# A change to a kernel

A Trainium2 kernel in Tile. Each change is traced through the code before it is run; then its result is given, and at the end why.

## The kernel

This version passes the check below.

~~~python
import math
from contextlib import ExitStack
import concourse.bass as bass
import concourse.tile as tile
from concourse import mybir
from concourse.bass import ts
from concourse.masks import make_identity, make_upper_triangular
from concourse._compat import with_exitstack
F32 = mybir.dt.float32
AF = mybir.ActivationFunctionType
ALU = mybir.AluOpType
AX = mybir.AxisListType
PSUM = bass.MemoryType.PSUM
P = 128
HEADS = 16
DH = 64
NE = 8
LN_EPS = 1e-5
CAP = 4096
@with_exitstack
def kernel_body(
    ctx: ExitStack,
    tc: tile.TileContext,
    x: bass.AP,
    cx: bass.AP,
    wq: bass.AP,
    wk: bass.AP,
    wv: bass.AP,
    wo: bass.AP,
    bo: bass.AP,
    wg: bass.AP,
    bg: bass.AP,
    w1: bass.AP,
    b1: bass.AP,
    w2: bass.AP,
    b2: bass.AP,
    gamma: bass.AP,
    beta: bass.AP,
    out: bass.AP,
):
    nc = tc.nc
    NB, S, D = x.shape
    DC = cx.shape[2]
    INNER = wq.shape[1]
    HID = w1.shape[2]
    TB = 4
    NBLK = NB // TB
    TOK = TB * S
    KD = D // P
    CK = 96
    KC = DC // CK
    NHP = HEADS // 2
    NHC = HID // P
    HALF = INNER // 2
    NTOK = NB * S
    NFULL = (2 * NTOK - NE * 255 + 255) // 256
    NPART = (2 * NTOK - NFULL * 256) // P + NE - 1
    OLD = NBLK // 2
    EARLY = (2 * OLD * TOK - NE) // 256 + NE
    AHEAD = 6
    assert AHEAD <= (2 * OLD * TOK - NE * 255 + 255) // 256
    SLOTS = 12 * CAP
    const = ctx.enter_context(tc.tile_pool(name="const", bufs=1))
    keep = ctx.enter_context(tc.tile_pool(name="keep", bufs=1))
    ident = const.tile([P, P], F32, name="ident")
    make_identity(nc, ident)
    mhalf = const.tile([P, TB], F32, name="mhalf")
    nc.gpsimd.memset(mhalf, -0.5)
    euler = const.tile([P, TB], F32, name="euler")
    nc.gpsimd.memset(euler, math.e)
    rev = const.tile([P, NE], F32, name="rev")
    nc.gpsimd.iota(
        rev, pattern=[[-1, NE]], base=NE, channel_multiplier=0, allow_small_or_imprecise_dtypes=True
    )
    U32 = mybir.dt.int32
    lower = const.tile([P, P], F32, name="lower")
    make_upper_triangular(nc, lower, val=1.0, diag=False)
    ones = const.tile([P, P], F32, name="ones")
    nc.gpsimd.memset(ones, 1.0)
    ebase = const.tile([P, NE], F32, name="ebase")
    nc.gpsimd.iota(
        ebase, pattern=[[CAP, NE]], base=0, channel_multiplier=0, allow_small_or_imprecise_dtypes=True
    )
    tokid = const.tile([P, NB], U32, name="tokid")
    nc.gpsimd.iota(tokid, pattern=[[S, NB]], base=0, channel_multiplier=1)
    spare = const.tile([P, P, 2], U32, name="spare")
    nc.gpsimd.memset(spare, 0)
    nc.gpsimd.iota(spare[:, :, 0], pattern=[[1, P]], base=NTOK, channel_multiplier=0)
    zrow = const.tile([P, D], F32, name="zrow")
    nc.gpsimd.memset(zrow, 0.0)
    dram = ctx.enter_context(tc.tile_pool(name="dram", bufs=1, space=bass.MemoryType.DRAM))
    slots = dram.tile([SLOTS, 2], U32, name="slots")
    xrows = dram.tile([NTOK + P, D], F32, name="xrows")
    total = dram.tile([NTOK + P, D], F32, name="total")
    BW = NHC + D
    biases = dram.tile([NE, P, BW], F32, name="biases")
    def block(t, blk):
        return t[blk * TOK : (blk + 1) * TOK, :].rearrange("(t s) d -> s t d", s=S)
    DATA = mybir.DependencyInfo(mybir.DependencyClass.Sync, mybir.DependencyReason.DATA)
    placed, prefill = [], []
    def place_slots(at, info):
        s = nc.gpsimd.indirect_dma_start(
            out=slots, out_offset=bass.IndirectOffsetOnAxis(ap=at, axis=0), in_=info, in_offset=None
        )
        nc.gpsimd.memset(apart, 0.0)
        for p in placed:
            tc.declare_no_dep(s.ins, p.ins, reason="rows of their own")
        tc.add_manual_dep(s.ins, prefill[0].ins.name, DATA, reason="spare tokens first")
        placed.append(s)
    xres = [keep.tile([P, TB, D], F32, name=f"xres{i}", tag=f"xres{i}") for i in range(NBLK)]
    apart = keep.tile([1, 1], F32, name="apart")
    taken = keep.tile([P, NE], F32, name="taken")
    taken_old = keep.tile([P, NE], F32, name="taken_old")
    nc.gpsimd.memset(taken, 0.0)
    def tile_stats(pool, src, mv, t):
        st = pool.tile([P, 6], F32, name="bnst", tag="bnst")
        nc.vector.bn_stats(st, src[:, t, :])
        nc.vector.bn_aggr(mv[:, t, :], st)
    def deviation(pool, mv, rstd):
        ve = pool.tile([P, TB], F32, name="ve", tag="ve")
        nc.vector.tensor_scalar_add(ve, mv[:, :, 1], LN_EPS)
        nc.gpsimd.tensor_tensor(rstd, ve, mhalf, ALU.pow)
    def layer_stats(pool, src, mv, rstd):
        for t in range(TB):
            tile_stats(pool, src, mv, t)
        deviation(pool, mv, rstd)
    ET = mybir.EngineType
    aw = ctx.enter_context(tc.tile_pool(name="aw", bufs=1))
    a2 = ctx.enter_context(tc.tile_pool(name="a2", bufs=2))
    a4 = ctx.enter_context(tc.tile_pool(name="a4", bufs=4))
    sm = ctx.enter_context(tc.tile_pool(name="sm", bufs=2))
    tp = ctx.enter_context(tc.tile_pool(name="tp", bufs=1))
    f3 = ctx.enter_context(tc.tile_pool(name="f3", bufs=3))
    fs = ctx.enter_context(tc.tile_pool(name="fs", bufs=4))
    ps = ctx.enter_context(tc.tile_pool(name="ps", bufs=8, space=PSUM))
    def bank(name):
        return ps.tile([P, TB, P], F32, name=name, tag="bank")
    def flat(t):
        return t.rearrange("p t s -> p (t s)")
    NG = 2 * NE
    NRUN = NFULL + NPART
    WHO, ROWS, WEIGHTS = 6, 4, 2
    def steps(n, by, name, base=0):
        t = tp.tile([P, n], F32, name=name)
        nc.gpsimd.iota(
            t, pattern=[[by, n]], base=base, channel_multiplier=0, allow_small_or_imprecise_dtypes=True
        )
        return t
    upto = tp.tile([P, NG, NG], F32, name="upto")
    nc.gpsimd.memset(upto, 1.0)
    nc.gpsimd.affine_select(
        out=upto, in_=upto, pattern=[[1, NG], [-1, NG]], compare_op=ALU.is_ge, fill=0.0, base=0, channel_multiplier=0
    )
    region = tp.tile([P, 2, NE], F32, name="region")
    nc.gpsimd.iota(
        region, pattern=[[0, 2], [CAP, NE]], base=0, channel_multiplier=0, allow_small_or_imprecise_dtypes=True
    )
    starts = steps(CAP // 256, 256, "starts")
    by256 = steps(CAP // 256, 256, "by256", 256)
    by128 = steps(CAP // P, P, "by128")
    indices = steps(max(NFULL, NPART), 1, "indices")
    def at_rows(t, n, e):
        return t.unsqueeze(1).to_broadcast([P, n, e])
    def at_cols(t, n, e):
        return t.unsqueeze(2).to_broadcast([P, n, e])
    def new(n, name, size=None):
        return tp.tile([P, size or n], F32, name=name, tag=f"t_{name}")[:, :n]
    def pair(name):
        return tp.tile([P, 2, NE], F32, name=name, tag=f"t_{name}")
    def line(t):
        return t.rearrange("p c e -> p (c e)")
    def how_many(x, marks, op, name):
        n = marks.shape[1]
        hit = tp.tile([P, NE, n], F32, name=f"{name}_hit", tag=f"t_hit{n}")
        nc.vector.tensor_tensor(hit, at_cols(x, NE, n), at_rows(marks, NE, n), op)
        r = new(NE, name)
        nc.vector.tensor_reduce(r, hit, AX.X, ALU.add)
        return r
    def spans(x, g):
        m = tp.tile([P, g, g], F32, name="spans", tag=f"t_spans{g}")
        nc.vector.tensor_tensor(m, upto[:, :g, :g], at_rows(x, g, g), ALU.mult)
        ends = new(g, f"ends{g}")
        nc.vector.tensor_reduce(ends, m, AX.X, ALU.add)
        begins = new(g, f"begins{g}")
        nc.vector.tensor_tensor(begins, ends, x, ALU.subtract)
        return begins, ends
    def fill(rows, g, begins, ends, add, size):
        n = rows.shape[1]
        idx = indices[:, :n]
        over = tp.tile([P, n, g], F32, name="over", tag=f"t_over{n}")
        nc.vector.tensor_tensor(over, at_rows(ends, n, g), at_cols(idx, n, g), ALU.is_le)
        its = new(n, f"its{n}")
        nc.vector.tensor_reduce(its, over, AX.X, ALU.add)
        mine = tp.tile([P, n, g], F32, name="mine", tag=f"t_mine{n}")
        nc.vector.tensor_tensor(mine, at_rows(begins, n, g), at_cols(idx, n, g), ALU.is_le)
        nc.vector.tensor_tensor(mine, mine, over, ALU.subtract)
        nc.vector.tensor_tensor(mine, mine, at_rows(add, n, g), ALU.mult)
        base = new(n, f"base{n}")
        nc.vector.tensor_reduce(base, mine, AX.X, ALU.add)
        nc.vector.scalar_tensor_tensor(rows, idx, float(size), base, ALU.mult, ALU.add)
        return its
    def full_runs(count, old, table, used):
        n = table.shape[1]
        whole = how_many(count, by256, ALU.is_ge, "whole")
        each = pair("each")
        nc.vector.tensor_tensor(each[:, 0, :], old, whole, ALU.min)
        nc.vector.tensor_tensor(each[:, 0, :], each[:, 0, :], used, ALU.subtract)
        nc.vector.tensor_tensor(whole, whole, used, ALU.subtract)
        nc.vector.tensor_tensor(each[:, 1, :], whole, each[:, 0, :], ALU.subtract)
        begins, ends = spans(line(each), NG)
        add = pair("add")
        nc.vector.scalar_tensor_tensor(line(add), begins, -256.0, line(region), ALU.mult, ALU.add)
        nc.vector.scalar_tensor_tensor(add[:, 1, :], each[:, 0, :], 256.0, add[:, 1, :], ALU.mult, ALU.add)
        for c in range(2):
            nc.vector.scalar_tensor_tensor(add[:, c, :], used, 256.0, add[:, c, :], ALU.mult, ALU.add)
        yield
        its = fill(table[:, :, 0], NG, begins, ends, line(add), 256)
        second = new(n, f"second{n}")
        nc.vector.tensor_scalar(second, its, float(NE), -float(NE), ALU.is_ge, ALU.mult)
        nc.vector.tensor_tensor(table[:, :, 1], its, second, ALU.add)
        took = pair("took")
        nc.vector.tensor_scalar(line(took), begins, -1.0, float(n), ALU.mult, ALU.add)
        nc.vector.tensor_scalar_max(line(took), line(took), 0.0)
        nc.vector.tensor_tensor(line(took), line(took), line(each), ALU.min)
        now = new(NE, "used")
        nc.vector.tensor_tensor(now, took[:, 0, :], took[:, 1, :], ALU.add)
        nc.vector.tensor_tensor(now, now, used, ALU.add)
        yield
        return now
    def counted(parts):
        pc = flat(bank("pcount"))
        counts = pair("counts")
        for c, t in enumerate(parts):
            nc.tensor.matmul(pc[:, ts(c, NE)], lhsT=ones, rhs=t, start=True, stop=True)
        n = len(parts) * NE
        nc.vector.tensor_copy(line(counts)[:, :n], pc[:, :n])
        return counts
    tables = []
    def done(table):
        t = tp.tile([P, table.shape[1], 2], U32, name="tabi", tag=f"t_tabi{len(tables)}")
        nc.vector.tensor_copy(t, table)
        tables.append(t)
    NREST = NFULL - AHEAD
    order = [(0, i, 2) for i in range(AHEAD)]
    longs = [(1, i, 2) for i in range(EARLY - AHEAD)]
    shorts = [(1, NREST + i, 1) for i in range(NPART)]
    while shorts:
        order.append(shorts.pop(0))
        if len(shorts) > len(longs):
            order.append(shorts.pop(0))
        if longs:
            order.append(longs.pop(0))
    order += longs
    order += [(1, i, 2) for i in range(EARLY - AHEAD, NREST)]
    old = tp.tile([P, NE], F32, name="old")
    def first_runs(result):
        count = counted((taken_old,))[:, 0, :]
        nc.vector.tensor_copy(old, how_many(count, starts, ALU.is_gt, "old_now"))
        yield
        whole = how_many(count, by256, ALU.is_ge, "whole")
        begins, ends = spans(whole, NE)
        add = new(NE, "add128")
        nc.vector.scalar_tensor_tensor(add, begins, -256.0, ebase, ALU.mult, ALU.add)
        yield
        table = tp.tile([P, AHEAD, 2], F32, name="table0")
        its = fill(table[:, :, 0], NE, begins, ends, add, 256)
        yield
        nc.vector.tensor_copy(table[:, :, 1], its)
        used = new(NE, "now")
        nc.vector.tensor_scalar(used, begins, -1.0, float(AHEAD), ALU.mult, ALU.add)
        nc.vector.tensor_scalar_max(used, used, 0.0)
        nc.vector.tensor_tensor(used, used, whole, ALU.min)
        done(table)
        result.append(used)
        yield
    def all_runs(used):
        count = counted((taken,))[:, 0, :]
        table = tp.tile([P, NRUN - AHEAD, 2], F32, name="table1")
        used = yield from full_runs(count, old, table[:, :NREST, :], used)
        left = new(NE, "left")
        nc.vector.scalar_tensor_tensor(left, used, -256.0, count, ALU.mult, ALU.add)
        part = how_many(left, by128, ALU.is_gt, "part")
        begins, ends = spans(part, NE)
        add = new(NE, "add128")
        nc.vector.scalar_tensor_tensor(add, begins, -float(P), ebase, ALU.mult, ALU.add)
        nc.vector.scalar_tensor_tensor(add, used, 256.0, add, ALU.mult, ALU.add)
        rows = table[:, NREST:, :]
        its = fill(rows[:, :, 0], NE, begins, ends, add, P)
        none = new(NPART, "none")
        nc.vector.tensor_scalar(none, its, float(NE), float(NE * CAP), ALU.is_ge, ALU.mult)
        nc.vector.tensor_tensor(rows[:, :, 0], rows[:, :, 0], none, ALU.add)
        nc.vector.tensor_scalar_min(rows[:, :, 1], its, float(NE - 1))
        done(table)
        yield
    whos, weights, rows_of, turned, hiddens = {}, {}, {}, {}, {}
    def fetch_who(m):
        k, i, nt = order[m]
        row = nc.sync.value_load(tables[k][0:1, i, 0:1], min_val=0, max_val=SLOTS - 256)
        who = f3.tile([P, nt, 2], U32, name=f"who{m}", tag="who", bufs=10)
        got = nc.sync.dma_start(
            out=who, in_=slots[bass.ds(row, nt * P), :].rearrange("(t p) c -> p t c", p=P)
        )
        while placed:
            tc.add_manual_dep(got.ins, placed.pop().ins.name, DATA, reason="all slots are placed")
        whos[m] = who
    def fetch_weights(m):
        k, i, nt = order[m]
        e = nc.sync.value_load(tables[k][0:1, i, 1:2], min_val=0, max_val=NE - 1)
        if m % 3 == 1:
            w1t = a2.tile([P, KD, HID], F32, name=f"w1_{m}", tag="v")
            w2t = a2.tile([P, NHC, D], F32, name=f"w2_{m}", tag="v")
        else:
            both = a2.tile([P, 2, KD * HID], F32, name=f"w_{m}", tag="oT")
            w1t = both[:, 0, :].rearrange("p (k h) -> p k h", k=KD)
            w2t = both[:, 1, :].rearrange("p (c d) -> p c d", c=NHC)
        nc.sync.dma_start(out=w1t, in_=w1[bass.ds(e, 1)].rearrange("o (k p) h -> p (o k) h", p=P))
        bt = f3.tile([P, BW], F32, name=f"b_{m}", tag="b")
        nc.sync.dma_start(out=bt, in_=biases[bass.ds(e, 1)].rearrange("o p f -> (o p) f"))
        nc.sync.dma_start(out=w2t, in_=w2[bass.ds(e, 1)].rearrange("o (k p) d -> p (o k) d", p=P))
        weights[m] = w1t, bt, w2t
    def reach(rows, m):
        return rows[: OLD * TOK, :] if m < AHEAD else rows
    def fetch_rows(m):
        nt = order[m][2]
        if m < 2:
            if m == 0:
                rows_of["pair"] = a2.tile([P, 2, nt, D], F32, name="xg_pair", tag="xnT")
            xg = rows_of["pair"][:, m]
        else:
            xg = a4.tile([P, nt, D], F32, name=f"xg{m}", tag=("pr", "prT")[m % 2])
        for t in range(nt):
            nc.gpsimd.indirect_dma_start(
                out=xg[:, t, :],
                out_offset=None,
                in_=reach(xrows, m),
                in_offset=bass.IndirectOffsetOnAxis(ap=whos[m][:, t, 0:1], axis=0),
            )
        rows_of[m] = xg
    def turn(m):
        nt, xg = order[m][2], rows_of.pop(m)
        px = flat(bank("px"))
        for k in range(KD):
            for t in range(nt):
                j = k * nt + t
                nc.tensor.transpose(px[:, ts(j, P)], xg[:, t, ts(k, P)], ident)
        xT = a2.tile([P, KD, nt * P], F32, name=f"xT{m}", tag="kT")
        nc.vector.tensor_copy(xT.rearrange("p k s -> p (k s)"), px[:, : KD * nt * P])
        turned[m] = xT
    def hidden(m, then=None, at=0):
        nt, xT = order[m][2], turned.pop(m)
        w1t, bt, w2t = weights[m]
        tag, half = ("ctx", "cT")[m % 2], NHC // 2
        hT = [a2.tile([P, half, nt * P], F32, name=f"hT{m}_{i}", tag=tag) for i in range(2)]
        for c in range(NHC):
            ph = flat(bank("ph"))
            for k in range(KD):
                nc.tensor.matmul(
                    ph[:, : nt * P], lhsT=w1t[:, k, ts(c, P)], rhs=xT[:, k, :], start=(k == 0), stop=(k == KD - 1)
                )
            nc.scalar.activation(hT[c // half][:, c % half, :], ph[:, : nt * P], AF.Gelu, bias=bt[:, c : c + 1])
            if c == at and then is not None:
                then()
        hiddens[m] = hT
    added, early = [], []
    def outputs(m, then=None):
        nt, who, hT = order[m][2], whos.pop(m), hiddens.pop(m)
        mine = []
        w1t, bt, w2t = weights.pop(m)
        for t in range(nt):
            py = flat(bank("py"))
            for c in range(NHC):
                nc.tensor.matmul(
                    py[:, :D],
                    lhsT=hT[c // (NHC // 2)][:, c % (NHC // 2), ts(t, P)],
                    rhs=w2t[:, c, :],
                    start=(c == 0),
                    stop=(c == NHC - 1),
                )
            y = f3.tile([P, D], F32, name=f"y{m}_{t}", tag="y")
            nc.vector.tensor_tensor(y, py[:, :D], bt[:, NHC:], ALU.add)
            nc.vector.tensor_scalar(y, y, who[:, t, 1:2].bitcast(F32), None, ALU.mult)
            if t > 0:
                nc.gpsimd.memset(apart, 0.0)
            add = nc.gpsimd.indirect_dma_start(
                out=reach(total, m),
                out_offset=bass.IndirectOffsetOnAxis(ap=who[:, t, 0:1], axis=0),
                in_=y,
                in_offset=None,
                compute_op=ALU.add,
            )
            for other in mine:
                tc.declare_no_dep(add.ins, other.ins, reason="tokens of their own")
            for other in added:
                tc.add_manual_dep(add.ins, other.ins.name, DATA, reason="the run before")
            if m >= NRUN - 2:
                for other in early:
                    tc.declare_no_dep(add.ins, other.ins, reason="no tokens of the first blocks")
            mine.append(add)
            if t == 0 and then is not None:
                then()
        added[:] = mine
    NQ = NHP // 2
    KL = DC - P
    ctx.enter_context(tc.manual_schedule(engines={ET.PE, ET.DVE, ET.Activation, ET.Pool, ET.SP}))
    ctxs = {}
    def load_ctx(blk):
        t = a2.tile([P, TB, 2 * P], F32, name=f"ctx{blk}", tag="ctx")
        src = cx[ts(blk, TB)].rearrange("b s d -> s b d")
        nc.sync.dma_start(out=t[:, :, :DC], in_=src)
        nc.sync.dma_start(out=t[:, :, DC:], in_=src[:, :, P:])
        ctxs[blk] = t
    def load_x(blk):
        nc.sync.dma_start(out=xres[blk], in_=x[ts(blk, TB)].rearrange("b s d -> s b d"))
    wkm = aw.tile([P, INNER], F32, name="wkm")
    wkl = aw.tile([P, NQ, P], F32, name="wkl")
    wvm = aw.tile([P, INNER], F32, name="wvm")
    wvl = aw.tile([P, INNER], F32, name="wvl")
    wq_sb = aw.tile([P, KD, INNER], F32, name="wq_sb")
    wo_sb = aw.tile([P, NHP, D], F32, name="wo_sb")
    GW = P // TB
    wg_sb = aw.tile([P, KD, GW], F32, name="wg_sb")
    bo_sb = aw.tile([P, D], F32, name="bo_sb")
    bg_sb = aw.tile([P, NE], F32, name="bg_sb")
    first, second = slice(0, HALF), slice(HALF, INNER)
    wqr = wq.rearrange("(k p) i -> p k i", p=P)
    wkr = wk[P:, :].rearrange("p (q c i) -> c p q i", c=2, i=P)
    def load_wv(half, queue):
        for j in range(2):
            queue.dma_start(out=wvl[ts(j, KL), half], in_=wv[P:, half])
        queue.dma_start(out=wvm[:, half], in_=wv[:P, half])
    load_ctx(0)
    for j in range(2):
        nc.scalar.dma_start(out=wkl[ts(j, KL)], in_=wkr[j])
    nc.scalar.dma_start(out=wkm[:, first], in_=wk[:P, first])
    load_wv(first, nc.scalar)
    load_x(0)
    nc.sync.dma_start(out=wq_sb[:, :, first], in_=wqr[:, :, first])
    load_wv(second, nc.sync)
    nc.sync.dma_start(out=wkm[:, second], in_=wk[:P, second])
    nc.sync.dma_start(out=wq_sb[:, :, second], in_=wqr[:, :, second])
    load_x(1)
    load_ctx(1)
    nc.sync.dma_start(out=bo_sb, in_=bo.partition_broadcast(P))
    nc.sync.dma_start(out=wo_sb, in_=wo.rearrange("(k p) d -> p k d", p=P))
    nc.gpsimd.memset(wg_sb, 0.0)
    nc.sync.dma_start(out=wg_sb[:, :, :NE], in_=wg.rearrange("(k p) e -> p k e", p=P))
    nc.sync.dma_start(out=bg_sb, in_=bg.partition_broadcast(P))
    prefill.append(nc.sync.dma_start(
        out=slots.rearrange("(p r k) c -> p r k c", p=P, k=P),
        in_=spare.unsqueeze(1).to_broadcast([P, SLOTS // P // P, P, 2]),
    ))
    nc.sync.dma_start(out=xrows[NTOK:, :], in_=zrow)
    nc.sync.dma_start(out=total[NTOK:, :], in_=zrow)
    for blk in range(2, NBLK):
        load_x(blk)
    ball = a2.tile([P, NE, BW], F32, name="ball", tag="oT")
    brows = tp.tile([NE * NHC, P], F32, name="brows")
    nc.sync.dma_start(out=brows, in_=b1.rearrange("e (c p) -> (e c) p", p=P))
    nc.sync.dma_start(out=ball[:, :, NHC:], in_=b2.partition_broadcast(P))
    def biases_table():
        pb = flat(bank("pb"))
        nc.tensor.transpose(pb[:, : NE * NHC], brows, ident[: NE * NHC, : NE * NHC])
        nc.vector.tensor_copy(ball[:, :, :NHC], pb[:, : NE * NHC].rearrange("p (e c) -> p e c", c=NHC))
        nc.sync.dma_start(out=biases.rearrange("e p f -> p e f"), in_=ball)
    cTs, xnTs = {}, {}
    def turn_context(blk):
        c = ctxs.pop(blk)
        cT = a2.tile([P, 2, TOK], F32, name=f"cT{blk}", tag="cT")
        for k in range(2):
            pt = bank(f"ptc{k}")
            for t in range(TB):
                nc.tensor.transpose(pt[:, t, :], c[:, t, ts(k, P)], ident)
            if blk == 0:
                nc.vector.tensor_copy(cT[:, k, :], flat(pt))
            else:
                nc.scalar.copy(cT[:, k, :], flat(pt))
        cTs[blk] = cT
        if blk + 2 < NBLK:
            load_ctx(blk + 2)
    def normalise(src, mv, rstd, dst):
        for t in range(TB):
            nc.vector.tensor_scalar(
                dst[:, t, :], src[:, t, :], mv[:, t, 0:1], rstd[:, t : t + 1], ALU.subtract, ALU.mult
            )
    def turn_rows(rows, dst):
        for k in range(KD):
            pt = bank(f"ptx{k}")
            for t in range(TB):
                nc.tensor.transpose(pt[:, t, :], rows[:, t, ts(k, P)], ident)
            nc.vector.tensor_copy(dst[:, k, :], flat(pt))
    normed, stats = {}, {}
    def stats_x(blk):
        mv = sm.tile([P, TB, 2], F32, name=f"mv{blk}", tag="mv")
        rstd = sm.tile([P, TB], F32, name=f"rstd{blk}", tag="rstd")
        layer_stats(sm, xres[blk], mv, rstd)
        stats[blk] = mv, rstd
    def norm_x(blk):
        mv, rstd = stats.pop(blk)
        xn = a2.tile([P, TB, D], F32, name=f"xn{blk}", tag="rows")
        normalise(xres[blk], mv, rstd, xn)
        normed[blk] = xn
    def add_bias(blk):
        nc.vector.tensor_tensor(
            xres[blk], xres[blk], bo_sb.unsqueeze(1).to_broadcast([P, TB, D]), ALU.add
        )
    def turn_x(blk):
        xnT = a2.tile([P, KD, TOK], F32, name=f"xnT{blk}", tag="xnT")
        turn_rows(normed.pop(blk), xnT)
        xnTs[blk] = xnT
    pks, pvs, vals, kTs, qTs = {}, {}, {}, {}, {}
    def keys_rest(j):
        blk, q = divmod(j, NQ)
        pks[j] = [flat(bank(f"pk{c}")) for c in range(2)]
        for c in range(2):
            r = ts(c, KL)
            nc.tensor.matmul(pks[j][c], lhsT=wkl[r, q, :], rhs=cTs[blk][r, 1, :], start=True, stop=False)
    def keys(j):
        blk, q = divmod(j, NQ)
        kT = a2.tile([P, 2, TOK], F32, name=f"kT{j}", tag="kT")
        for c, pk in enumerate(pks.pop(j)):
            nc.tensor.matmul(
                pk, lhsT=wkm[:, ts(2 * q + c, P)], rhs=cTs[blk][:, 0, :], start=False, stop=True
            )
            nc.vector.tensor_copy(kT[:, c, :], pk)
        kTs[j] = kT
    def values_rest(blk, half, i):
        pvs[blk, half, i] = [flat(bank(f"pv{c}")) for c in range(2)]
        for c in range(2):
            r = ts(c, KL)
            nc.tensor.matmul(
                pvs[blk, half, i][c],
                lhsT=cTs[blk][r, 1, ts(2 * i + c, S)],
                rhs=wvl[r, ts(half, HALF)],
                start=True,
                stop=False,
            )
    def values(blk, half, i):
        if i == 0:
            vals[blk, half] = a2.tile([P, TB, HALF], F32, name=f"v{blk}_{half}", tag="v")
        for c, pv in enumerate(pvs.pop((blk, half, i))):
            t = 2 * i + c
            nc.tensor.matmul(
                pv, lhsT=cTs[blk][:, 0, ts(t, S)], rhs=wvm[:, ts(half, HALF)], start=False, stop=True
            )
            nc.scalar.copy(vals[blk, half][:, t, :], pv)
    def queries(j):
        blk, q = divmod(j, NQ)
        qT = a2.tile([P, 2, TOK], F32, name=f"qT{j}", tag="qT")
        for c in range(2):
            pq = flat(bank(f"pq{c}"))
            for k in range(KD):
                nc.tensor.matmul(
                    pq,
                    lhsT=wq_sb[:, k, ts(2 * q + c, P)],
                    rhs=xnTs[blk][:, k, :],
                    start=(k == 0),
                    stop=(k == KD - 1),
                )
            nc.scalar.activation(qT[:, c, :], pq, AF.Copy, scale=DH**-0.5)
        qTs[j] = qT
    raw, probs = {}, {}
    def attend(j):
        kT, qT = kTs.pop(j), qTs.pop(j)
        pss = []
        for c in range(2):
            pss += [bank(f"pss{c}{h}") for h in range(2)]
            for t in range(TB):
                for h in range(2):
                    nc.tensor.matmul(
                        pss[2 * c + h][:, t, :],
                        lhsT=qT[ts(h, DH), c, ts(t, S)],
                        rhs=kT[ts(h, DH), c, ts(t, S)],
                        start=True,
                        stop=True,
                    )
        raw[j] = []
        for h in range(4):
            nmax = sm.tile([P, TB], F32, name="nmax", tag="nmax", bufs=4)
            nc.vector.tensor_reduce(nmax, pss[h], AX.X, ALU.max, negate=True)
            pr = a4.tile([P, TB, S], F32, name="pr", tag="pr")
            den = sm.tile([P, TB], F32, name="den", tag="den", bufs=4)
            for t in range(TB):
                nc.scalar.activation(
                    pr[:, t, :],
                    pss[h][:, t, :],
                    AF.Exp,
                    bias=nmax[:, t : t + 1],
                    accum_out=den[:, t : t + 1],
                )
            raw[j].append((pr, den))
    def divide(j):
        probs[j] = []
        for pr, den in raw.pop(j):
            rden = sm.tile([P, TB], F32, name="rden", tag="rden", bufs=4)
            nc.vector.reciprocal(rden, den)
            nc.vector.tensor_tensor(pr, pr, rden.unsqueeze(2).to_broadcast([P, TB, S]), ALU.mult)
            probs[j].append(pr)
    prTs = {}
    def turn_probs(j):
        prTs[j] = []
        for h, pr in enumerate(probs.pop(j)):
            pt = bank(f"ptp{h}")
            for t in range(TB):
                nc.tensor.transpose(pt[:, t, :], pr[:, t, :], ident)
            prT = a4.tile([P, TB, S], F32, name="prT", tag="prT")
            if h % 2 == 0:
                nc.vector.tensor_copy(prT, pt)
            else:
                nc.scalar.copy(prT, pt)
            prTs[j].append(prT)
    oTs = {}
    def weigh(j):
        blk, q = divmod(j, NQ)
        if q == 0:
            oTs[blk] = a2.tile([P, NHP, TOK], F32, name=f"oT{blk}", tag="oT")
        v = vals[blk, q // (NQ // 2)]
        for c in range(2):
            po = bank(f"po{c}")
            c0 = ((2 * q + c) % (NHP // 2)) * P
            for t in range(TB):
                for h in range(2):
                    nc.tensor.matmul(
                        po[ts(h, DH), t, :],
                        lhsT=v[:, t, c0 + h * DH : c0 + (h + 1) * DH],
                        rhs=prTs[j][2 * c + h][:, t, :],
                        start=True,
                        stop=True,
                    )
            nc.vector.tensor_copy(oTs[blk][:, 2 * q + c, :], flat(po))
        prTs.pop(j)
    def project(blk, t):
        pw = flat(bank("pw"))
        for k in range(NHP):
            nc.tensor.matmul(
                pw[:, :D],
                lhsT=oTs[blk][:, k, ts(t, S)],
                rhs=wo_sb[:, k, :],
                start=(k == 0),
                stop=(k == NHP - 1),
            )
        nc.vector.tensor_tensor(xres[blk][:, t, :], pw[:, :D], xres[blk][:, t, :], ALU.add)
        if t == 0:
            stats[blk] = (
                sm.tile([P, TB, 2], F32, name=f"mv2_{blk}", tag="mv"),
                sm.tile([P, TB], F32, name=f"rstd2_{blk}", tag="rstd"),
            )
        mv, rstd = stats[blk]
        tile_stats(sm, xres[blk], mv, t)
        if t == TB - 1:
            deviation(sm, mv, rstd)
    gated = {}
    def norm_gate(blk):
        mv, rstd = stats.pop(blk)
        rows = a2.tile([P, TB, D], F32, name=f"rows{blk}", tag="rows")
        normalise(xres[blk], mv, rstd, rows)
        nc.sync.dma_start(out=block(xrows, blk), in_=rows)
        nc.sync.dma_start(out=block(total, blk), in_=rows)
        gated[blk] = rows
    def turn_gate(blk):
        xnT2 = aw.tile([P, KD, TOK], F32, name=f"xnT2_{blk}", tag="xnT2")
        turn_rows(gated.pop(blk), xnT2)
        gated[blk] = xnT2
    def gate(blk):
        xnT2 = gated.pop(blk)
        pg = flat(bank("pg"))
        for k in range(KD):
            for t in range(TB):
                nc.tensor.matmul(
                    pg[ts(t, GW), :P],
                    lhsT=wg_sb[:, k, :],
                    rhs=xnT2[:, k, ts(t, P)],
                    start=(k == 0),
                    stop=(k == KD - 1),
                )
        lgT = sm.tile([P, P], F32, name="lgT", tag="lgT", bufs=1)
        nc.vector.tensor_copy(lgT, pg[:, :P])
        gated[blk] = lgT, pg[:, P : 2 * P]
    def turn_logits(blk):
        lgT, pg = gated.pop(blk)
        nc.tensor.transpose(pg, lgT, ident)
        logits[blk] = pg.rearrange("p (t e) -> p t e", e=GW)
    logits = {}
    full = [P, TB, NE]
    def first_max(src, n):
        m = sm.tile([P, TB], F32, name=f"m{n}", tag=f"m{n}")
        nc.vector.tensor_reduce(m, src, AX.X, ALU.max)
        eq = sm.tile(full, F32, name=f"eq{n}", tag=f"eq{n}")
        nc.vector.tensor_tensor(eq, src, m.unsqueeze(2).to_broadcast(full), ALU.is_equal)
        nc.vector.tensor_tensor(eq, eq, rev.unsqueeze(1).to_broadcast(full), ALU.mult)
        r = sm.tile([P, TB], F32, name=f"r{n}", tag=f"r{n}")
        nc.vector.tensor_reduce(r, eq, AX.X, ALU.max)
        oh = sm.tile(full, F32, name=f"oh{n}", tag=f"oh{n}")
        nc.vector.tensor_tensor(oh, eq, r.unsqueeze(2).to_broadcast(full), ALU.is_equal)
        return m, oh
    def choose_first(blk):
        lg = sm.tile(full, F32, name="lg", tag="lg")
        nc.vector.tensor_tensor(
            lg, logits.pop(blk)[:, :, :NE], bg_sb.unsqueeze(1).to_broadcast(full), ALU.add
        )
        chosen[blk] = lg, *first_max(lg, 1)
    def choose_second(blk):
        lg, m1, oh1 = chosen[blk]
        lg2 = sm.tile(full, F32, name="lg2", tag="lg2")
        nc.vector.scalar_tensor_tensor(lg2, oh1, -3.0e38, lg, ALU.mult, ALU.add)
        m2, oh2 = first_max(lg2, 2)
        d = sm.tile([P, TB], F32, name="d", tag="d")
        nc.vector.tensor_tensor(d, m2, m1, ALU.subtract)
        ex = sm.tile([P, TB], F32, name="ex", tag="ex")
        nc.gpsimd.tensor_tensor(ex, euler, d, ALU.pow)
        chosen[blk] = oh1, oh2, ex
    def count_chosen(blk):
        oh1, oh2, ex = chosen[blk]
        mask = sm.tile(full, F32, name="mask", tag="mask")
        nc.vector.tensor_tensor(mask, oh1, oh2, ALU.add)
        before = sm.tile(full, F32, name="before", tag="before")
        nc.vector.tensor_copy(before[:, 0, :], taken)
        for t in range(1, TB):
            nc.vector.tensor_tensor(before[:, t, :], before[:, t - 1, :], mask[:, t - 1, :], ALU.add)
        nc.vector.tensor_tensor(taken, before[:, TB - 1, :], mask[:, TB - 1, :], ALU.add)
        if blk == OLD - 1:
            nc.vector.tensor_copy(taken_old, taken)
        chosen[blk] = oh1, oh2, ex, mask, before
    chosen, ranks = {}, {}
    def rank(blk):
        mask, before = chosen[blk][3:]
        pr = bank("prank")
        nc.tensor.matmul(pr[:, 0, : TB * NE], lhsT=lower, rhs=mask.rearrange("p t e -> p (t e)"), start=True, stop=False)
        nc.tensor.matmul(pr[:, 0, : TB * NE], lhsT=ones, rhs=before.rearrange("p t e -> p (t e)"), start=False, stop=True)
        ranks[blk] = pr[:, 0, : TB * NE].rearrange("p (t e) -> p t e", e=NE)
    def route(blk):
        oh1, oh2, ex = chosen.pop(blk)[:3]
        s1 = sm.tile([P, TB], F32, name="s1", tag="s1")
        nc.vector.tensor_scalar_add(s1, ex, 1.0)
        nc.vector.reciprocal(s1, s1)
        s2 = sm.tile([P, TB], F32, name="s2", tag="s2")
        nc.vector.tensor_tensor(s2, ex, s1, ALU.mult)
        place = sm.tile(full, F32, name="place", tag="place")
        nc.vector.tensor_tensor(place, ranks.pop(blk), ebase.unsqueeze(1).to_broadcast(full), ALU.add)
        at = sm.tile([P, 2, TB], F32, name="at", tag="at")
        info = sm.tile([P, 2, TB, 2], U32, name="info", tag="info")
        for c, (oh, s) in enumerate(((oh1, s1), (oh2, s2))):
            nc.vector.tensor_tensor(oh, oh, place, ALU.mult)
            nc.vector.tensor_reduce(at[:, c, :], oh, AX.X, ALU.add)
            nc.vector.tensor_copy(info[:, c, :, 0], tokid[:, ts(blk, TB)])
            nc.vector.tensor_copy(info[:, c, :, 1].bitcast(F32), s)
        ati = sm.tile([P, 2, TB], U32, name="ati", tag="ati")
        nc.vector.tensor_copy(ati, at)
        for t in range(TB):
            for c in range(2):
                place_slots(ati[:, c, t : t + 1], info[:, c, t, :])
    NSTEP = NBLK * NQ
    def share(j):
        blk, q = divmod(j, NQ)
        return (blk, 1, q) if q < 2 else (blk + 1, 0, q - 2)
    def has(j):
        return j < NSTEP and share(j)[0] < NBLK
    turn_context(0)
    keys_rest(0)
    values_rest(0, 0, 0)
    values_rest(0, 0, 1)
    stats_x(0)
    norm_x(0)
    keys(0)
    values(0, 0, 0)
    values(0, 0, 1)
    turn_x(0)
    queries(0)
    attend(0)
    add_bias(0)
    keys_rest(1)
    values_rest(*share(0))
    last = NBLK - 1
    first, used = [], []
    for j in range(NSTEP - 1):
        blk, q = divmod(j, NQ)
        past, more = blk > 0, blk < last
        keys(j + 1)
        if has(j):
            values(*share(j))
        divide(j)
        if q == 0:
            if blk > 1:
                route(blk - 2)
            if more:
                stats_x(blk + 1)
        if q == 1 and more:
            norm_x(blk + 1)
        if q == 2:
            if past:
                norm_gate(blk - 1)
            if more:
                add_bias(blk + 1)
        if q == 3 and past:
            choose_second(blk - 1)
        queries(j + 1)
        turn_probs(j)
        if q == 0 and more:
            turn_context(blk + 1)
        if q == 1 and more:
            turn_x(blk + 1)
        if q == 2 and past:
            turn_gate(blk - 1)
        if q == 3 and past:
            count_chosen(blk - 1)
        if j == 1:
            biases_table()
        if j == 5 * NQ:
            first = first_runs(used)
        if blk in (5, 6) and q < 2:
            next(first)
        if j == NSTEP - 6:
            for m in range(AHEAD):
                fetch_who(m)
        if j == NSTEP - 4:
            fetch_rows(0)
            fetch_rows(1)
        if q < 2 and past:
            project(blk - 1, 2 * q)
            project(blk - 1, 2 * q + 1)
        if j == NSTEP - 3:
            fetch_weights(0)
        if j == NSTEP - 2:
            turn(0)
        weigh(j)
        if q == 2 and past:
            gate(blk - 1)
        attend(j + 1)
        if q == 2 and past:
            turn_logits(blk - 1)
            choose_first(blk - 1)
        if q == 3 and past:
            rank(blk - 1)
        if j + 2 < NSTEP:
            keys_rest(j + 2)
        if has(j + 1):
            values_rest(*share(j + 1))
    j = NSTEP - 1
    choose_second(last - 1)
    divide(j)
    hidden(0)
    turn_probs(j)
    fetch_rows(2)
    count_chosen(last - 1)
    rank(last - 1)
    weigh(j)
    fetch_weights(1)
    gamma_sb = aw.tile([P, D], F32, name="gamma_sb", tag="bo_sb")
    nc.sync.dma_start(out=gamma_sb, in_=gamma.partition_broadcast(P))
    beta_sb = aw.tile([P, D], F32, name="beta_sb", tag="wkl")
    nc.sync.dma_start(out=beta_sb, in_=beta.partition_broadcast(P))
    route(last - 1)
    fetch_rows(3)
    project(last, 0)
    project(last, 1)
    turn(1)
    project(last, 2)
    project(last, 3)
    fetch_weights(2)
    norm_gate(last)
    fetch_rows(4)
    fetch_rows(5)
    hidden(1)
    turn(2)
    outputs(0, lambda: turn_gate(last))
    gate(last)
    fetch_weights(3)
    def logits_last():
        turn_logits(last)
        choose_first(last)
        choose_second(last)
        count_chosen(last)
    hidden(2, logits_last, 0)
    rank(last)
    turn(3)
    rest = all_runs(used.pop())
    route(last)
    next(rest)
    outputs(1, lambda: next(rest))
    fetch_weights(4)
    next(rest)
    for m in range(AHEAD, AHEAD + WHO):
        fetch_who(m)
    hidden(3)
    turn(4)
    outputs(2)
    fetch_weights(5)
    fetch_rows(6)
    fetch_rows(7)
    hidden(4)
    turn(5)
    outputs(3)
    fetch_weights(6)
    fetch_rows(8)
    fetch_rows(9)
    hidden(5)
    turn(6)
    outputs(4)
    fetch_weights(7)
    accs, scales, stored = {}, {}, {}
    ADDED = (OLD, OLD + 1)
    def of_block(t, blk):
        return t[ts(blk, TB)].rearrange("b s d -> s b d")
    def put_residual(blk):
        nc.vector.tensor_tensor(
            xres[blk], xres[blk], beta_sb.unsqueeze(1).to_broadcast([P, TB, D]), ALU.add
        )
        if blk in ADDED:
            stored[blk] = nc.sync.dma_start(out=of_block(out, blk), in_=xres[blk])
    def load_sums(blk, n=1):
        tag = ("qT", "xnT", "rows", "wkm", "wvm")[blk // 2 if blk < 6 else blk - 3]
        acc = (a2 if blk < 6 else aw).tile([P, TB, D], F32, name=f"acc{blk}", tag=tag)
        accs[blk] = acc
        loads = []
        for i in range(n):
            own = slice(blk * TOK + i * TOK // n, blk * TOK + (i + 1) * TOK // n)
            got = nc.sync.dma_start(
                out=acc[:, ts(i, TB // n), :], in_=total[own, :].rearrange("(t s) d -> s t d", s=S)
            )
            for other in added:
                tc.add_manual_dep(got.ins, other.ins.name, DATA, reason="these sums are complete")
            loads.append(got)
        return loads
    def measure(blk, tiles=range(TB)):
        if blk not in scales:
            scales[blk] = (
                fs.tile([P, TB, 2], F32, name="mv3", tag="mv3"),
                fs.tile([P, TB], F32, name="rstd3", tag="rstd3"),
            )
        mv, rstd = scales[blk]
        for t in tiles:
            tile_stats(fs, accs[blk], mv, t)
        if TB - 1 in tiles:
            deviation(fs, mv, rstd)
    def scale(blk):
        acc = accs[blk]
        mv, rstd = scales.pop(blk)
        shift = fs.tile([P, TB], F32, name="shift", tag="shift")
        nc.vector.scalar_tensor_tensor(shift, mv[:, :, 0], -1.0, rstd, ALU.mult, ALU.mult)
        for t in range(TB):
            nc.scalar.activation(
                acc[:, t, :], acc[:, t, :], AF.Identity, bias=shift[:, t : t + 1], scale=rstd[:, t : t + 1]
            )
    def multiply(blk, tiles=slice(0, TB)):
        piece = accs[blk][:, tiles, :]
        w = piece.shape[1]
        nc.vector.tensor_tensor(piece, piece, factors[0].unsqueeze(1).to_broadcast([P, w, D]), ALU.mult)
    def add_residual(blk, tiles=slice(0, TB)):
        piece = accs[blk][:, tiles, :]
        nc.vector.tensor_tensor(piece, piece, xres[blk][:, tiles, :], ALU.add)
    def store(blk, tiles=slice(0, TB)):
        nc.sync.dma_start(out=of_block(out, blk)[:, tiles, :], in_=accs[blk][:, tiles, :])
    def send(blk):
        add = nc.gpsimd.dma_start(out=of_block(out, blk), in_=accs.pop(blk), accum_op=ALU.add)
        tc.add_manual_dep(add.ins, stored[blk].ins.name, DATA, reason="the residual first")
    L = NRUN - 1
    pending = AHEAD - 1
    for m in range(AHEAD, L - 1):
        if m + WHO < NRUN:
            fetch_who(m + WHO)
        if m + ROWS < NRUN:
            fetch_rows(m + ROWS)
        if m + WEIGHTS < NRUN:
            fetch_weights(m + WEIGHTS)
        hidden(m)
        turn(m + 1)
        outputs(pending)
        pending = m
        if m - AHEAD - 4 in range(NBLK):
            put_residual(m - AHEAD - 4)
    turn(L)
    outputs(L - 2)
    for blk in range(OLD):
        early += load_sums(blk)
    hidden(L - 1)
    hidden(L)
    pf = flat(bank("factors"))
    nc.scalar.copy(pf[:, :D], gamma_sb)
    factors = [pf[:, :D]]
    measure(0)
    measure(1)
    scale(0)
    measure(2)
    scale(1)
    def third():
        measure(3)
        scale(2)
    def second():
        multiply(1)
        scale(3)
        multiply(2)
    outputs(L - 1, third)
    multiply(0)
    outputs(L, second)
    multiply(3)
    for blk in range(2):
        add_residual(blk)
        store(blk)
    for blk in range(OLD, NBLK):
        load_sums(blk, TB if blk == OLD else 1)
    for blk in range(2, OLD):
        add_residual(blk)
        store(blk)
    measure(OLD)
    measure(OLD + 1, range(2))
    for blk in range(OLD, NBLK - 1):
        scale(blk)
        measure(blk + 1, range(2, TB))
        if blk + 2 < NBLK:
            measure(blk + 2, range(2))
        multiply(blk)
        if blk in ADDED:
            send(blk)
    scale(last)
    add_residual(last - 1)
    store(last - 1)
    for h in range(2):
        tiles = slice(h * TB // 2, (h + 1) * TB // 2)
        multiply(last, tiles)
        add_residual(last, tiles)
        store(last, tiles)
_INS = [
    "x",
    "ctx_768",
    "L0_xattn_Wq",
    "L0_xattn_Wk",
    "L0_xattn_Wv",
    "L0_xattn_Wo",
    "L0_xattn_bo",
    "L0_ffn_Wg",
    "L0_ffn_bg",
    "L0_ffn_W1",
    "L0_ffn_b1",
    "L0_ffn_W2",
    "L0_ffn_b2",
    "L0_ffn_gamma",
    "L0_ffn_beta",
]
_OUTS = [((32, 128, 256), "float32")]
def kernel(**inputs):
    import numpy as _np
    import concourse.bacc as _bacc
    import concourse.tile as _tile
    from concourse import mybir as _mybir
    from concourse.bass_utils import run_bass_kernel_spmd as _run
    nc = _bacc.Bacc("TRN2", target_bir_lowering=False, num_devices=1)
    arrays, args = {}, []
    for name in _INS:
        a = _np.ascontiguousarray(inputs[name])
        arrays[f"in_{name}_dram"] = a
        args.append(nc.dram_tensor(f"in_{name}_dram", a.shape, _mybir.dt.from_np(a.dtype), kind="ExternalInput").ap())
    for i, (shape, dtype) in enumerate(_OUTS):
        dt = _mybir.dt.from_np(_np.dtype(dtype))
        args.append(nc.dram_tensor(f"out_{i}_dram", shape, dt, kind="ExternalOutput").ap())
    with _tile.TileContext(nc) as tc:
        kernel_body(tc, *args)
    r = _run(nc, [arrays], core_ids=[0])
    got = tuple(r.results[0][f"out_{i}_dram"] for i in range(len(_OUTS)))
    return got[0]
~~~

## The check

Each version is built for the chip and then run in the instruction-level simulator with its race detector on. The run must end, and the outputs must be finite and agree with the reference within bounds. A version can fail by a data race, a semaphore race, a deadlock, NaN or inf, wrong values, a read of memory that it has not written, or a refusal by the build. The simulator fills memory that was never written with NaN and refuses most reads of bytes that still belong to an earlier tile. Tile gives a tile its slot at its first write; tiles of one tag take their slots in the order in which the code first writes them, while other ready work may be reordered; a deadlock over slots is found when the kernel is built.

## Change 1, to the kernel above

~~~diff
--- before.py
+++ after.py
@@ -139,6 +139,7 @@
         return t.rearrange("p t s -> p (t s)")
     NG = 2 * NE
     NRUN = NFULL + NPART
+    SPARE = 3
     WHO, ROWS, WEIGHTS = 6, 4, 2
     def steps(n, by, name, base=0):
         t = tp.tile([P, n], F32, name=name)
@@ -243,7 +244,7 @@
     NREST = NFULL - AHEAD
     order = [(0, i, 2) for i in range(AHEAD)]
     longs = [(1, i, 2) for i in range(EARLY - AHEAD)]
-    shorts = [(1, NREST + i, 1) for i in range(NPART)]
+    shorts = [(1, NREST + i, 1) for i in range(NPART - SPARE)]
     while shorts:
         order.append(shorts.pop(0))
         if len(shorts) > len(longs):
@@ -252,6 +253,8 @@
             order.append(longs.pop(0))
     order += longs
     order += [(1, i, 2) for i in range(EARLY - AHEAD, NREST)]
+    MAIN = NRUN - SPARE
+    order += [(1, NREST + NPART - SPARE + i, 1) for i in range(SPARE)]
     old = tp.tile([P, NE], F32, name="old")
     def first_runs(result):
         count = counted((taken_old,))[:, 0, :]
@@ -303,10 +306,10 @@
         while placed:
             tc.add_manual_dep(got.ins, placed.pop().ins.name, DATA, reason="all slots are placed")
         whos[m] = who
-    def fetch_weights(m):
+    def fetch_weights(m, apart=False):
         k, i, nt = order[m]
         e = nc.sync.value_load(tables[k][0:1, i, 1:2], min_val=0, max_val=NE - 1)
-        if m % 3 == 1:
+        if m % 3 == 1 or apart:
             w1t = a2.tile([P, KD, HID], F32, name=f"w1_{m}", tag="v")
             w2t = a2.tile([P, NHC, D], F32, name=f"w2_{m}", tag="v")
         else:
@@ -314,7 +317,7 @@
             w1t = both[:, 0, :].rearrange("p (k h) -> p k h", k=KD)
             w2t = both[:, 1, :].rearrange("p (c d) -> p c d", c=NHC)
         nc.sync.dma_start(out=w1t, in_=w1[bass.ds(e, 1)].rearrange("o (k p) h -> p (o k) h", p=P))
-        bt = f3.tile([P, BW], F32, name=f"b_{m}", tag="b")
+        bt = f3.tile([P, BW], F32, name=f"b_{m}", tag="b_apart" if apart else "b", bufs=1 if apart else 3)
         nc.sync.dma_start(out=bt, in_=biases[bass.ds(e, 1)].rearrange("o p f -> (o p) f"))
         nc.sync.dma_start(out=w2t, in_=w2[bass.ds(e, 1)].rearrange("o (k p) d -> p (o k) d", p=P))
         weights[m] = w1t, bt, w2t
@@ -392,7 +395,7 @@
                 tc.declare_no_dep(add.ins, other.ins, reason="tokens of their own")
             for other in added:
                 tc.add_manual_dep(add.ins, other.ins.name, DATA, reason="the run before")
-            if m >= NRUN - 2:
+            if MAIN - 2 <= m < MAIN:
                 for other in early:
                     tc.declare_no_dep(add.ins, other.ins, reason="no tokens of the first blocks")
             mine.append(add)
@@ -952,23 +955,39 @@
     def send(blk):
         add = nc.gpsimd.dma_start(out=of_block(out, blk), in_=accs.pop(blk), accum_op=ALU.add)
         tc.add_manual_dep(add.ins, stored[blk].ins.name, DATA, reason="the residual first")
-    L = NRUN - 1
+    L = MAIN - 1
     pending = AHEAD - 1
     for m in range(AHEAD, L - 1):
-        if m + WHO < NRUN:
+        if m + WHO < MAIN:
             fetch_who(m + WHO)
-        if m + ROWS < NRUN:
+        if m + ROWS < MAIN:
             fetch_rows(m + ROWS)
-        if m + WEIGHTS < NRUN:
+        if m + WEIGHTS < MAIN:
             fetch_weights(m + WEIGHTS)
         hidden(m)
-        turn(m + 1)
+        if m < L - 2:
+            turn(m + 1)
         outputs(pending)
         pending = m
         if m - AHEAD - 4 in range(NBLK):
             put_residual(m - AHEAD - 4)
+    outputs(L - 2)
+    spare_used = nc.values_load(
+        tables[1][0:1, NREST + NPART - SPARE, 0:1],
+        engines=[ET.PE, ET.DVE, ET.Activation, ET.Pool, ET.SP],
+        min_val=0,
+        max_val=SLOTS - 256,
+    )
+    with tc.If(spare_used < NE * CAP):
+        for m in range(MAIN, NRUN):
+            fetch_who(m)
+            fetch_rows(m)
+            fetch_weights(m, True)
+            turn(m)
+            hidden(m)
+            outputs(m)
+    turn(L - 1)
     turn(L)
-    outputs(L - 2)
     for blk in range(OLD):
         early += load_sums(blk)
     hidden(L - 1)
~~~

### Trace

**Step 1. The hunks.**
- `SPARE = 3` is a new constant.
- `shorts` gets `NPART - SPARE` entries. `MAIN = NRUN - SPARE` follows, and three short runs go at the end of `order`.
- `fetch_weights(m, apart=False)`: with `apart`, the weights take tag `v` and the biases a new tag `b_apart` with one buffer.
- `outputs`: the no-dependency window against `early` becomes `MAIN - 2 <= m < MAIN`.
- Tail: `L = MAIN - 1`, prefetch bounds become `MAIN`, the last in-loop `turn` is skipped, and `outputs(L - 2)` moves up. A register `spare_used` guards a `tc.If` over runs 43 to 45, then `turn(L - 1)`, `turn(L)`.

**Step 2. Counts.** With 4096 tokens, NFULL = 6407 // 256 = 25, NPART = 1792/128 + 7 = 21, and NRUN = 46. EARLY = 15 + 8 = 23, AHEAD = 6, NREST = 19, MAIN = 43 and L = 42.
`order` starts with 6 entries. The loop then mixes 18 shorts with 17 longs. On the first trip 17 shorts against 17 longs does not satisfy `len(shorts) > len(longs)`, so it alternates and ends on a short at index 40. Full rows 17 and 18 become 41 and 42. That is 6 + 35 + 2 = 43, so the spares are 43, 44 and 45, with table rows 37, 38 and 39 of 40. Every row appears once.

**Step 3. Is the guard right?** It reads row `NREST + NPART - SPARE` = 37, the first spare. In `all_runs`, `its >= NE` adds `NE * CAP` = 32768. For an unused row every expert has `begins <= idx` and `ends <= idx`, so `mine` is 0 and the row is 128·idx + 32768, at most 35328, below `SLOTS - 256` = 48896. A used row lies in some expert's region, below 32768. `ends` is cumulative, so an unused row 37 means 38 and 39 are unused too. A used row 37 with unused 38 processes prefilled spare tokens, which have rows NTOK onward in `xrows` and `total`. The guard therefore drops no work. `tables[1]` was written by `done(table)` well before, and `fetch_who` already loads registers from it.

**Step 4. The loop by hand.** m = 6: who 12, rows 10, weights 8, `hidden(6)`, `turn(7)`, `outputs(5)`. m = 20: `hidden(20)`, `turn(21)`, `outputs(19)`. m = 38: the last rows, 42. m = 39: `turn(40)`, since 39 < 40. m = 40: weights 42, `hidden(40)`, no turn, `outputs(39)`. Then `outputs(40)` follows outside. Who 42 came at m = 36. `put_residual` needs m = 10 to 17, all within range. No run is skipped or output twice.

**Step 5. Slots at the branch.** Live are rows 41 (`prT`) and 42 (`pr`), weights 41 (41 % 3 = 2, `oT`) and 42 (`oT`), two `b` tiles, and who 41 and 42.
- `v`: the last user was run 40 (40 % 3 = 1), finished by `outputs(40)` before the branch. Run 43 takes both slots, and 44 waits only for `hidden(43)` and `outputs(43)`, already earlier in the code.
- `kT`: `turn(41)` was deferred, so both slots are free. `turn(41)` and `turn(42)` take them later, as two pending turns.
- `ctx`/`cT`: no `hiddens` entry is pending.
- `b_apart`: one slot, released by `outputs` of the previous spare.
- `oT`: weights 42 at m = 40 want the slot of run 39, freed by `outputs(39)` in the same trip. PE needs nothing that SP issues later for that. No cycle appears.

**Step 6. Space.** The wide tiles match HID = 1024; the shape is not printed. Bytes per partition: const 3808, keep 32836, aw 36128, a2 98304, a4 16384, sm about 3700, tp about 9600, f3 6400, fs about 420. The sum is near 207580. `b_apart` adds 264 · 4 = 1056, giving about 208640. The Trainium skill gives about 208 KiB usable, 212992 bytes. Some 4.3 KB remain, more than small-tile padding is likely to take.

**Step 7. Do the spares break the `early` claim?** The early loads read sums of blocks 0 to 3, and a spare short run may hold such tokens. The spares are issued before `early += load_sums(blk)`, when `early` is empty. Only 41 and 42 get `declare_no_dep`. These are overall full runs 23 and 24, beyond the EARLY bound on runs that may hold old tokens, as before. The claim still holds.

**Step 8. Ordering through the branch.** After the body, `added` holds the add of run 45, which sits inside the `If`. `outputs(41)` and `load_sums` attach manual edges to it from outside. If the branch is skipped, does anything order the add of run 40 before the add of 41? Run 40 can share a token with 41, and the skill warns that accumulating DMAs on the same bytes need the earlier one's semaphore; queue order is not enough. The `total` access of run 41 is still tracked by Tile against earlier writes of `total`, and no `declare_no_dep` removes 40 against 41 or 40 against the early loads. Tile schedules the `If` as one unit and makes its semaphores. The printed lines leave this dependency in place; how a manual edge into a closed branch is lowered is not printed.

**Step 9. Operands in the branch.** Five engines hold the register and take the branch, covering every engine used inside. Gather and scatter stay on Pool, plain loads on SP, and PSUM is read by DVE and ACT only. All matmul groups close before the branch. The parameter `apart` hides the tile of that name only within `fetch_weights`, which does not use the tile. `fetch_who` finds `placed` already emptied by run 6, whose SP wait precedes it on the same queue.

**Step 10. Weighing.** Counts, slots, space and the guard close. The riskiest new access is the add of run 41 after a skipped branch. It is closed by Tile's own tracking of `total`. The residual doubt is a manual edge into the branch, met as a build refusal or a race. The forecast is a pass.

Verdict before the run: it passes the check (chance of passing: 66 in 100).

### Result

The version passed the check.

## Why change 1 passed

A near version deadlocked:

~~~text
DeadlockException: Deadlock detected!
Tile w1_43_10590 (needed by I-10565, BassTileConditionalBlock from kernel.py::974) is waiting for a slot of tag 'v' of pool 'a2' (bufs=2); only 1 of that tag's slots is held (by w2_40_10320), but this control-flow block can't start until as many are free as its body uses.
If the tiles on a line above must be live at the same time, raise bufs= for their tag or give some of them another tag.
  line 1066, in kernel: with _tile.TileContext(nc) as tc:
~~~

From that version to this one:

~~~diff
--- before.py
+++ after.py
@@ -307,8 +307,8 @@
             tc.add_manual_dep(got.ins, placed.pop().ins.name, DATA, reason="all slots are placed")
         whos[m] = who
-    def fetch_weights(m):
+    def fetch_weights(m, apart=False):
         k, i, nt = order[m]
         e = nc.sync.value_load(tables[k][0:1, i, 1:2], min_val=0, max_val=NE - 1)
-        if m % 3 == 1:
+        if m % 3 == 1 or apart:
             w1t = a2.tile([P, KD, HID], F32, name=f"w1_{m}", tag="v")
             w2t = a2.tile([P, NHC, D], F32, name=f"w2_{m}", tag="v")
@@ -318,5 +318,5 @@
             w2t = both[:, 1, :].rearrange("p (c d) -> p c d", c=NHC)
         nc.sync.dma_start(out=w1t, in_=w1[bass.ds(e, 1)].rearrange("o (k p) h -> p (o k) h", p=P))
-        bt = f3.tile([P, BW], F32, name=f"b_{m}", tag="b")
+        bt = f3.tile([P, BW], F32, name=f"b_{m}", tag="b_apart" if apart else "b", bufs=1 if apart else 3)
         nc.sync.dma_start(out=bt, in_=biases[bass.ds(e, 1)].rearrange("o p f -> (o p) f"))
         nc.sync.dma_start(out=w2t, in_=w2[bass.ds(e, 1)].rearrange("o (k p) d -> p (o k) d", p=P))
@@ -966,20 +966,27 @@
             fetch_weights(m + WEIGHTS)
         hidden(m)
-        turn(m + 1)
+        if m < L - 2:
+            turn(m + 1)
         outputs(pending)
         pending = m
         if m - AHEAD - 4 in range(NBLK):
             put_residual(m - AHEAD - 4)
-    spare_used = nc.values_load(tables[1][0:1, NREST + NPART - SPARE, 0:1], engines=[ET.PE, ET.DVE, ET.Activation, ET.Pool, ET.SP], min_val=0, max_val=SLOTS - 256)
+    outputs(L - 2)
+    spare_used = nc.values_load(
+        tables[1][0:1, NREST + NPART - SPARE, 0:1],
+        engines=[ET.PE, ET.DVE, ET.Activation, ET.Pool, ET.SP],
+        min_val=0,
+        max_val=SLOTS - 256,
+    )
     with tc.If(spare_used < NE * CAP):
         for m in range(MAIN, NRUN):
             fetch_who(m)
             fetch_rows(m)
-            fetch_weights(m)
+            fetch_weights(m, True)
             turn(m)
             hidden(m)
             outputs(m)
+    turn(L - 1)
     turn(L)
-    outputs(L - 2)
     for blk in range(OLD):
         early += load_sums(blk)
~~~

The place where it could most easily have broken is slots at the `tc.If`. The message states the rule: a control-flow block "can't start until as many are free as its body uses". Tile schedules an `If` as one unit.

In the near version `outputs(L - 2)`, with L - 2 = 40, stood after the block. `hidden(40)` had released `w1_40`, but `w2_40`, the holder the message names, is read only in `outputs(40)`. Run 43 has 43 % 3 = 1, so it needs both `v` slots. The block waited for `w2_40`, whose release was coded behind the block.

This version puts `outputs(L - 2)` before the `If`, so both `v` slots free. Its other lines clear tags likely to have blocked too (not run separately). `m % 3 == 1 or apart` keeps runs 44 and 45 off `oT`, whose two slots weights 41 and 42 hold. `b_apart` avoids `b`, where 41 and 42 leave one of three. `if m < L - 2` defers `turn(41)`, leaving both `kT` slots free.

On a chip. No chip run of this version is shown, and a pass in the simulator leaves that open.

The trace in hindsight. The forecast was right. Step 5 decided it: it clears `v`, `kT`, `ctx`/`cT` and `b_apart` at the branch and finds `oT` free of cycles. It did not state the block-wide slot rule.

Step 6 is false: "tp about 9600". Recounted, the `tp` tiles and tags come to 10900 bytes, so the sum with `b_apart` is about 209930, and "Some 4.3 KB remain" becomes about 3.1 KB before padding. The conclusion holds. HID = 1024 there was a guess.

The result settles the doubt in steps 8 and 10 over manual edges into the branch, for the build, and in the simulator only for the way through the `If` that the run took, which is not printed; step 8 rested on unprinted lowering.

To carry over. When a body is put inside a Tile `If`, count for each tag the slots the body uses against those held by tiles whose last reader is coded after the block.
